# A change to a kernel

A Trainium2 kernel in raw Bass. Each change is traced through the code before it is run; then its result is given, and at the end why.

## The inputs

From the reference program:

~~~python
kernel_name = 'mk_seq_preln_d1_jaxref_r4_1b314d'
_drawn_inputs = setup_inputs
def setup_inputs(seed: int=0):
    np.random.seed(seed)
    _w = jnp.asarray
    def _L0_attn_setup():
        import jax, jax.numpy as jnp
        import numpy as np
        N_HEADS = 16
        DIM = 256
        HEAD_DIM = DIM // N_HEADS
        key = jax.random.key(seed)
        k1, k2, k3, k4, k5 = jax.random.split(key, 5)
        x = jax.random.normal(k1, (4, 512, DIM), dtype=jnp.float32)
        s_attn = 1.0 / np.sqrt(DIM)
        W_attn = jax.random.normal(k2, (DIM, 3 * DIM), dtype=jnp.float32) * s_attn
        b_attn = jax.random.normal(k3, (3 * DIM,), dtype=jnp.float32) * 0.02
        W_proj = jax.random.normal(k4, (DIM, DIM), dtype=jnp.float32) * s_attn
        b_proj = jax.random.normal(k5, (DIM,), dtype=jnp.float32) * 0.02
        return {'x': x, 'W_attn': W_attn, 'b_attn': b_attn, 'W_proj': W_proj, 'b_proj': b_proj}
    _L0_attn_in = _L0_attn_setup()
    def _L0_ffn_setup():
        import jax, jax.numpy as jnp
        import numpy as np
        def _bitlinear(x, w_latent):
            scale = jax.lax.stop_gradient(jnp.clip(jnp.mean(jnp.abs(w_latent), axis=1, keepdims=True), 1e-05, None))
            tern = jnp.clip(jnp.round(w_latent / scale), -1.0, 1.0)
            w = w_latent + jax.lax.stop_gradient(tern - w_latent)
            return x @ (w * scale).T
        key = jax.random.key(seed)
        ks = jax.random.split(key, 6)
        dim, hidden, rank = (256, 1024, 16)
        B, S = (4, 1024)
        x = jax.random.normal(ks[0], (B, S, dim), dtype=jnp.float32)
        w_fc = 0.02 * jax.random.normal(ks[1], (hidden, dim), dtype=jnp.float32)
        w_proj = 0.02 * jax.random.normal(ks[2], (dim, hidden), dtype=jnp.float32)
        u = 0.02 * jax.random.normal(ks[3], (hidden, rank), dtype=jnp.float32)
        v = 0.02 * jax.random.normal(ks[4], (rank, dim), dtype=jnp.float32)
        fast_b = jax.random.normal(ks[5], (rank, rank), dtype=jnp.float32)
        gate = jnp.float32(0.05)
        return {'x': x, 'fast_b': fast_b, 'w_fc': w_fc, 'w_proj': w_proj, 'u': u, 'v': v, 'gate': gate}
    _L0_ffn_in = _L0_ffn_setup()
    _d = {'L0_attn_x': _L0_attn_in['x'], 'L0_attn_W_attn': _L0_attn_in['W_attn'], 'L0_attn_b_attn': _L0_attn_in['b_attn'], 'L0_attn_W_proj': _L0_attn_in['W_proj'], 'L0_attn_b_proj': _L0_attn_in['b_proj'], 'L0_ffn_fast_b': _L0_ffn_in['fast_b'], 'L0_ffn_w_fc': _L0_ffn_in['w_fc'], 'L0_ffn_w_proj': _L0_ffn_in['w_proj'], 'L0_ffn_u': _L0_ffn_in['u'], 'L0_ffn_v': _L0_ffn_in['v'], 'L0_ffn_gate': _L0_ffn_in['gate']}
    _x0 = _d['L0_attn_x']
    _d['L0_attn_x'] = jax.random.normal(jax.random.fold_in(jax.random.key(seed), 1), (4, 2048, 256), dtype=_x0.dtype)
    del _x0
    return _d
def setup_inputs(seed=0):
    import zlib
    import numpy as np
    out = dict(_drawn_inputs(seed))
    spreads = {}
    factors = {'L0_attn_b_proj': 2.932, 'L0_ffn_fast_b': 8.0, 'L0_ffn_u': 8.0, 'L0_ffn_v': 8.0}
    for name, (base, spread) in spreads.items():
        noise = np.random.default_rng([zlib.crc32(name.encode()), seed]).standard_normal(out[name].shape)
        drawn = base * np.exp(spread * noise) if base else spread * noise
        out[name] = jnp.asarray(drawn.astype(out[name].dtype))
    for name, factor in factors.items():
        out[name] = (out[name] * factor).astype(out[name].dtype)
    return out
~~~

## The kernel

This version passes the check below. Parts that the changes do not touch are left out, as marked.

~~~python
from contextlib import ExitStack
import concourse.bass as bass
from concourse import mybir
F32 = mybir.dt.float32
F32R = mybir.dt.float32r
BF16 = mybir.dt.bfloat16
ALU = mybir.AluOpType
ACT = mybir.ActivationFunctionType
AX = mybir.AxisListType
P = 128
BATCH, SEQ, DIM = 4, 2048, 256
HEADS = 16
HD = DIM // HEADS
HID = 1024
RANK = 16
SCALE = 0.25
EPS = 1e-5
KD = DIM // P
KH = HID // P
CH = 512
TT = CH // P
NCH = SEQ // CH
GH = 4
GROUPS = HEADS // GH
UNITS = BATCH * GROUPS
KT = SEQ // P
VW = 32
PARTS = 2
MROWS = 2
NEG = -1e30
ROW = 64
Q_PART = [0, 1, 0]
K_PART = [0, 0, 1]
TERMS = len(Q_PART) * HD
PAIRS = GH // 2
BANKS = 3
RING = 6
SLOTS = 2
STEPS = [step for c in range(NCH) for step in
         [(c, 1, [(j, 0, 0, CH)]) for j in range(TT * c + 1)]
         + [(c, 1, [(TT * c + 1, P, 0, 3 * P), (TT * c + 3, 3 * P, 3 * P, P)]), (c, 2, [(TT * c + 2, 2 * P, 0, 2 * P)])]]
NS = len(STEPS)
CHUNK_END = [s + 1 for s in range(NS) if s + 1 == NS or STEPS[s + 1][0] > STEPS[s][0]]
CHUNK_START = [0] + CHUNK_END[:-1]
# ... lines 45 to 50 stand in the diff
MAXES = [item for c in range(NCH) for item in
         [(c, [(p, t, i, 0, CH)]) for p in range(PAIRS) for t in range(TT) for i in range(c)]
         + [(c, [(p, 3, c, 0, CH)]) for p in range(PAIRS)]
         + [(c, [(p, 2, c, 0, 3 * P), (p, 0, c, 3 * P, P)]) for p in range(PAIRS)]
         + [(c, [(p, 1, c, 2 * P * p, 2 * P) for p in range(PAIRS)])]]
NM = len(MAXES)
MAX_END = [k + 1 for k in range(NM) if k + 1 == NM or MAXES[k + 1][0] > MAXES[k][0]]
LEAD = 40
ROWS_BEHIND = 6
def vector_masks(pieces):
    return pieces[0][4] != pieces[-1][4]
def items_at(x):
    y = x + LEAD
    got = [("item", (y >= NM, y % NM))]
    for what, z in (("found", y - 1), ("rows", y - ROWS_BEHIND)):
        if z >= 0 and z % NM + 1 in MAX_END:
            got.append((what, (z >= NM, MAX_END.index(z % NM + 1))))
    return got
OPENING = [got for x in range(-LEAD, 0) for got in items_at(x)]
OPENED_ROWS = len([x for what, x in OPENING if what == "rows"])
# ... lines 71 to 86 stand in the diff
def chunk_ended(s, back):
    e = s - back + 1
    before = e <= 0
    e = e + NS if before else e
    return (before, CHUNK_END.index(e)) if e in CHUNK_END else None
def zero(n):
    return isinstance(n, int) and n == 0
def over_chunks(eng, body):
    total = BATCH * NCH
    for n in range(total):
        body(n, n // 2, n % 2, total - 1 - n)
def split_products(pe, out, stationary, moving, start, stop):
    (sh, sl), (mh, ml) = stationary, moving
    pe.matmul(out, sh, mh, start=start, stop=False)
    pe.matmul(out, sh, ml, start=False, stop=False)
    return pe.matmul(out, sl, mh, start=False, stop=stop)
class Tensors:
    def __init__(self, nc, ctx):
        self.nc, self.ctx = nc, ctx
    def sb(self, name, shape, dt=F32, side="left"):
        return self.ctx.enter_context(self.nc.sbuf_tensor(name, shape, dt, side=side))
    def ps(self, name, shape, dt=F32):
        return self.ctx.enter_context(self.nc.psum_tensor(name, shape, dt))
    def sem(self, name):
        return self.ctx.enter_context(self.nc.semaphore(name))
class LateWeights:
    def __init__(self, nc, ctx, sems):
        t = Tensors(nc, ctx)
        right = "right"
        self.fc, self.proj = t.sb("fc", [P, KH, DIM], side=right), t.sb("proj", [P, KD, HID], side=right)
# ... lines 117 to 131 left out
class Lead:
    def __init__(self, nc, ctx):
        t = Tensors(nc, ctx)
        self.norm = HalfNorm(t, "mlp")
        self.acc_sb = [t.sb(f"acc_sb{i}", [P, CH]) for i in range(2)]
        self.sums = [t.sb(f"sums{i}", [P, GH * CH // P]) for i in range(2)]
        self.recip = [t.sb(f"recip{i}", [P, GH * CH // P]) for i in range(2)]
        self.acc_copied, self.recip_done = t.sem("acc_copied"), t.sem("recip_done")
# ... lines 140 to 147 left out
    def take_rooms(self, nc, ctx):
        t = Tensors(nc, ctx)
        right = "right"
        self.o_t, self.xn = t.sb("o_t", [P, 2, KD, CH], F32R, side=right), t.sb("mxn", [P, TT, DIM], side=right)
        with ExitStack() as prep:
            self.late = LateWeights(nc, prep, ctx)
        o_in0, r_in0 = t.sb("o_in0", [P, KD, CH], side=right), t.sb("r_in0", [P, KD, CH], side=right)
        self.x, self.x1 = t.sb("mx0", [P, TT, DIM], side=right), t.sb("x10", [P, TT, DIM], side=right)
        self.xn_t = t.sb("mxn_t", [P, 2, KD, CH], F32R, side=right)
        self.o_in = [o_in0, t.sb("o_in1", [P, KD, CH], side=right)]
        self.r_in = [r_in0, t.sb("r_in1", [P, KD, CH], side=right)]
        self.ps_s = t.ps("ps_s", [P, BANKS, CH])
        self.ps_m = t.ps("ps_m", [P, 2 * SLOTS, CH])
        self.ps_acc = t.ps("ps_acc", [P, CH])
# ... lines 162 to 165 left out
def load_o(sp, scr, dst_o, dst_r, loaded, n):
    o_dram = scr["o"].rearrange("b (k g) (h e) (c s) -> k b c (g h) e s", k=KD, e=VW, s=CH)
    r_dram = scr["r"].rearrange("b (k g) h (c s) -> k b c (g h) s", k=KD, s=CH)
    at = bass.ts(n // NCH, 1), bass.ts(n % NCH, 1)
    for k in range(KD):
        rows = o_dram[k][at].rearrange("o i h e s -> (o i h) e s")[:, 0:HD]
        sp.dma_start(dst_o[:, k], rows).then_inc(loaded, 16)
        rows = r_dram[k][at].rearrange("o i h (x s) -> (o i h) x s", x=1)
        sp.dma_start(dst_r[:, k], rows.to_broadcast([KD * GH, HD, CH])).then_inc(loaded, 16)
# ... lines 175 to 181 left out
def fill(pe, w_o, bank, count):
    for _ in range(count):
        pe.matmul(bank, w_o[:, 0, 0, 0:P], w_o[:, 0].rearrange("p k d -> p (k d)"), start=True, stop=True, skip_group_check=True)
def store_acc(sp, scr, lead, n, c):
    sp.wait_ge(lead.acc_copied, NCH * n + c + 1)
    acc_sb, sums = lead.acc_sb[c % 2], lead.sums[c % 2]
# ... lines 188 to 190 left out
    dst = scr["o"].rearrange("b g r (c s) -> b g c r s", s=CH)[bass.ts(n // GROUPS, 1), bass.ts(n % GROUPS, 1), c]
# ... lines 192 to 201 left out
def add_bias(pool, x, b_o, loaded, done, uses):
    pool.wait_ge(loaded, 16 * uses)
    for tt in range(TT):
        last = pool.tensor_tensor(x[:, tt], x[:, tt], b_o[:], ALU.add)
    last.then_inc(done, 1)
def project(pe, lead, w_o, n, i):
    ps_o = lead.ps_m[:, i]
# ... lines 209 to 211 left out
    for tt in (2 * i, 2 * i + 1):
        for k in range(KD):
            last = split_products(pe, ps_o[:, (tt % 2) * DIM:(tt % 2 + 1) * DIM],
                                  [lead.o_t[:, a, k, tt * P:(tt + 1) * P] for a in range(2)],
                                  [w_o[:, a, k] for a in range(2)], k == 0, k == KD - 1)
    last.then_inc(lead.o_ready, 1)
def turn_xn(pe, lead, ident, n):
# ... lines 219 to 221 left out
    for k in range(KD):
        for tt in range(TT):
            last = pe.transpose(lead.ps_m[:, 2 + k, tt * P:(tt + 1) * P], lead.xn[:, tt, k * P:(k + 1) * P], ident[:])
# ... lines 225 to 227 left out
def residual(dve, lead, x, x1, n, i):
    dve.wait_ge(lead.xb_done, n + 1)
    dve.wait_ge(lead.o_ready, 2 * n + i + 1)
    dve.tensor_tensor(flat(x1, i), lead.ps_m[:, i], flat(x, i), ALU.add).then_inc(lead.x1_ready, 1)
# ... lines 232 to 324 left out
class Shared:
    def __init__(self, nc, ctx, first):
        t, f = Tensors(nc, ctx), Tensors(nc, first)
        self.w_qkv = f.sb("w_qkv", [P, 2, KD, 3 * DIM], F32R, side="right")
        self.qs = f.sb("qs0", [P, NCH, PAIRS, CH], F32R, side="right")
        self.ks = f.sb("ks0", [P, NCH, PAIRS, CH], F32R, side="right")
        self.vs = f.sb("vs0", [P, KT, GH, VW], side="right")
        self.v_in = t.sb("v_dense", [P, KT, GH * HD])
        self.probs = t.sb("probs", [P, RING, GH, CH])
        self.ones = t.sb("ones", [ROW, ROW])
        self.ident_half = t.sb("ident_half", [P, 2, P], BF16)
        self.mask_half = t.sb("mask_half", [P, 2, P], BF16)
        self.ones_set, self.fixed_in = t.sem("ones_set"), t.sem("fixed_in")
        self.stack_in = [[t.sem(f"stack_in{i}_{c}") for c in range(NCH)] for i in range(2)]
        self.v_loaded, self.v_ready = t.sem("v_loaded"), t.sem("v_spread")
# ... lines 340 to 342 left out
        self.parts = [self.probs[:, 2 * i:2 * i + 2].rearrange("p a m s -> p m a s").bitcast(F32R) for i in range(2)]
        self.v_out = [self.probs[:, 4 + i, 0:2].rearrange("p a (t d) -> p (a t) d", d=DIM) for i in range(2)]
STACKS = [(c, r, slot) for c in range(NCH) for r in range(2) for slot in range(len(Q_PART))]
def load_stack(sp, scr, qs, ks, loaded, n, c, r, slot):
    for dst, name, slots in ((qs, "q", Q_PART), (ks, "k", K_PART)):
        src = scr[name].rearrange("b a (g p r d) (c s) -> b g a c r d p s", p=PAIRS, r=2, d=HD, s=CH)
        from_ = src[n // GROUPS, n % GROUPS, slots[slot], c, r]
        to = ROW * r + slot * HD
# ... lines 351 to 354 left out
def store_chunk(sp, scr, sh, n):
    u = n % 2
    for m in range(4):
        sp.wait_ge(sh.l_done, 4 * n + m + 1)
        dst = (scr["q"] if m < KD else scr["k"]).rearrange("b a (f d) (c s) -> b f c d a s", f=KD, s=CH)
# ... lines 360 to 364 left out
def spread_v(pool, sh, vs):
    pool.tensor_copy(vs[:, :, :, 0:HD], sh.v_in[:].rearrange("p j (h d) -> p j h d", d=HD)).then_inc(sh.v_ready, 1)
def load_ones(act, sh, ks):
    for r in range(2):
        for a in range(MROWS):
            row = ROW * r + TERMS + a
            act.dma_start(ks[row:row + 1].bitcast(F32).rearrange("o c p (x e) -> o (c p x) e", e=ROW), sh.ones[:]).then_inc(sh.fixed_in, 16)
FIXED = 2 * MROWS + 2 * 2 * 2
PRELOAD, PRELOADED = 8, 4
def build_qkv(nc, io, keep, scr, sh):
    with ExitStack() as ctx:
# ... lines 376 to 378 left out
        xn_t = [t.sb(f"xn_t{i}", [P, 2, KD, CH], F32R) for i in range(2)]
# ... lines 380 to 392 left out
        v_ready, v_copied, l_done = t.sem("v_ready"), sh.v_copied, sh.l_done
# ... lines 394 to 400 left out
        def _(sp):
# ... lines 402 to 410 left out
            for r in range(2):
                for half in range(2):
                    for dst, src in ((sh.ident_half, keep["ident_h"]), (sh.mask_half, keep["mask_h"])):
                        sp.dma_start(dst[ROW * r:ROW * (r + 1), half], src[ROW * half:ROW * (half + 1), :]).then_inc(sh.fixed_in, 16)
            sp.wait_ge(sh.ones_set, 1)
            load_ones(sp, sh, sh.ks)
            def body(n, used, u, left):
                if left > 0:
                    store_chunk(sp, scr, sh, n)
                for stack in STACKS[PRELOADED * max(0, n - PRELOAD):PRELOADED * max(0, n - PRELOAD + 1)]:
# ... lines 421 to 425 left out
                    load_stack(sp, scr, sh.qs, sh.ks, sh.stack_in[0], 0, *stack)
            over_chunks(sp, body)
        @block.gpsimd
        def _(pool):
# ... lines 430 to 432 left out
            pool.affine_select(out=keep["ident"][:], in_=keep["ident"][:], compare_op=ALU.not_equal, fill=1.0,
                               base=0, pattern=[[-1, P]], channel_multiplier=1)
            pool.affine_select(out=keep["mask"][:, 2 * P:], in_=keep["mask"][:, 2 * P:], compare_op=ALU.is_ge, fill=NEG,
# ... lines 436 to 445 left out
        def _(dve):
            def normalise(n, used, u):
                dve.wait_ge(x_in[u], 16 * (used + 1))
                if not (isinstance(n, int) and n < 2):
# ... lines 450 to 464 left out
            def body(n, used, u, left):
# ... lines 466 to 469 left out
                if not zero(used):
# ... lines 471 to 476 left out
                for i in range(2):
                    dve.wait_ge(v_ready, 2 * n + i + 1)
# ... lines 479 to 482 left out
                if n == 0:
                    dve.wait_ge(w_o_loaded, 16)
                    split(keep["w_o"], w_o_in[:], 3)
            over_chunks(dve, body)
        @block.scalar
        def _(act):
# ... lines 489 to 491 left out
            def body(n, used, u, left):
# ... lines 493 to 499 left out
                for m in range(4):
                    act.wait_ge(qk_ready, 4 * n + m + 1)
                    if m == 0 and not zero(used):
# ... lines 503 to 507 left out
        def _(pe):
            def transposes(n, u):
# ... lines 510 to 512 left out
                if not zero(n):
                    pe.wait_ge(xt_split, KD * n)
                for k in range(KD):
                    for tt in range(TT):
                        last = pe.transpose(ps_t[:, k, tt * P:(tt + 1) * P], xn[u][:, tt, k * P:(k + 1) * P], keep["ident"][:])
                    last.then_inc(xt_ready, 1)
            transposes(0, 0)
            def body(n, used, u, left):
# ... lines 521 to 525 left out
                for m in range(4):
                    if not zero(n):
# ... lines 528 to 534 left out
                for i in range(2):
                    if not zero(n):
                        pe.wait_ge(v_copied, 2 * (n - 1) + i + 1)
                    for s in range(2):
                        tt = 2 * i + s
                        for k in range(KD):
                            last = split_products(pe, ps_v[:, i, s * DIM:(s + 1) * DIM],
                                                  [xn_t[u][:, a, k, tt * P:(tt + 1) * P] for a in range(2)],
                                                  [sh.w_qkv[:, a, k, 2 * DIM:3 * DIM] for a in range(2)],
                                                  k == 0, k == KD - 1)
                    last.then_inc(v_ready, 1)
            over_chunks(pe, body)
def build_attention(nc, io, keep, scr, sh, lead):
    with ExitStack() as ctx:
        t = Tensors(nc, ctx)
        qs = [sh.qs, t.sb("qs1", [P, NCH, PAIRS, CH], F32R)]
        ks = [sh.ks, t.sb("ks1", [P, NCH, PAIRS, CH], F32R)]
        vs = [sh.vs, t.sb("vs1", [P, KT, GH, VW])]
        probs, ident_half, mask_half, stack_in = sh.probs, sh.ident_half, sh.mask_half, sh.stack_in
        maxes = [t.sb(f"maxes{i}", [P, 2, PAIRS, TT, NCH]) for i in range(2)]
        neg_max = [t.sb(f"neg_max{i}", [P, 2, PAIRS * TT]) for i in range(2)]
        max_parts = [t.sb(f"max_parts{i}", [P, 2, MROWS, PAIRS * TT], F32R) for i in range(2)]
        sums_masked = t.sb("sums_masked", [P, 4, 3 * P])
        max_rows = [t.sb(f"max_rows{i}", [MROWS * GH * TT, P], F32R) for i in range(2)]
        late = lead.late
        ps_s, ps_m, ps_acc = lead.ps_s, lead.ps_m, lead.ps_acc
        ring_filled, ring_taken = t.sem("ring_filled"), t.sem("ring_taken")
        taken_passed, probs_masked = t.sem("taken_passed"), t.sem("probs_masked")
        pv_done, loads_passed = t.sem("pv_done"), t.sem("loads_passed")
        slot_filled, slot_freed = t.sem("slot_filled"), t.sem("slot_freed")
# ... lines 565 to 567 left out
        acc_copied, acc_stored, recip_stored = lead.acc_copied, lead.acc_stored, lead.recip_stored
# ... lines 569 to 573 left out
        def uses(n, u, by):
            return by * (n // 2 + 1) if isinstance(n, int) else by // 2 * (n + 2 - u)
        def halves(n, c):
            return 2 * n + c // 2
        def early(n, c):
            return isinstance(n, int) and NCH * n + c < 2
        def ended(s, back, n, first):
            at = chunk_ended(s, back)
            return None if at is None or (at[0] and first) else (n - 1 if at[0] else n, at[1])
        def taken(n, k):
            return OPENED_ROWS + USES * n + k + 1
        def scores_taken(n, s, last):
            kinds = [(what, x) for what, x in order(s, last) if what in ("bank", "rows")]
            return taken(n, ring_uses(s, last) + kinds.index(("bank", banks_of(s) - 1)))
        def unit_of(x, n, u):
            return n + 1 if x[0] else n, 1 - u if x[0] else u, x[1]
        @block.sync
        def _(sp):
            first_load = PV_BEHIND + 2
# ... lines 593 to 599 left out
            def store_rows(u, c, copied):
                sp.wait_ge(ring_taken, copied)
                for r in range(2):
                    for a in range(MROWS):
                        dst = qs[u][ROW * r + TERMS + a:ROW * r + TERMS + a + 1, c].rearrange("o p (t q) -> o (p t) q", q=P)
                        row = (r * MROWS + a) * PAIRS * TT
# ... lines 606 to 611 left out
            for what, x in OPENING:
                if what == "rows":
                    opened += 1
                    store_rows(0, x[1], opened)
            def body(n, u, first, last):
# ... lines 617 to 619 left out
                for s in range(NS):
                    for what, x in order(s, last):
                        if what == "rows":
                            store_rows(*unit_of(x, n, u)[1:], taken(n, k))
                        k += what in ("bank", "rows")
                    if at := ended(s, PV_BEHIND + 1, n, first):
                        store_acc(sp, scr, lead, *at)
                    if at := ended(s, PV_BEHIND + 8, n, first):
                        store_recip(sp, scr, lead, *at)
                    if not last and first_load <= s < first_load + len(STACKS):
                        load_stack(sp, scr, qs[1 - u], ks[1 - u], stack_in[1 - u], n + 1, *STACKS[s - first_load])
                    if not last and s == first_load:
                        sp.wait_ge(sh.v_ready, n + 1)
                        load_v(sp, scr, sh, n + 1)
                    if last and s == LOADS_AT:
                        sp.wait_ge(ring_filled, OPENED_ROWS + USES * n)
                        sp.wait_ge(pv_done, NS * n)
# ... lines 637 to 651 left out
        def _(pool):
            pool.memset(vs[1][:], 1.0).then_inc(sh.ones_set, 1)
            pool.wait_ge(sh.ones_set, 3)
            def await_(n, sem, value, passed):
                if isinstance(n, int):
# ... lines 657 to 665 left out
            def mask(n, s, last):
                c, heads, blocks = STEPS[s]
                await_(n, ring_taken, scores_taken(n, s, last), taken_passed)
                rooms = probs[:, s % RING, 0:banks_of(s)].rearrange("p b (x q) -> p (b x) q", x=heads)
                for j, q0, col, width in blocks:
                    tile = rooms[:, :, col:col + P]
                    pool.affine_select(out=tile, in_=tile, compare_op=ALU.is_ge, fill=0.0, base=0,
                                       pattern=[[0, GH], [1, P]], channel_multiplier=-1).then_inc(probs_masked, 1)
            for what, x in OPENING:
                if what == "found":
                    split_max(0, x[1])
            def body(n, u, first, last):
                for s in range(NS):
                    for what, x in order(s, last):
                        if what == "found":
                            unit, _, c = unit_of(x, n, u)
                            split_max(unit, c)
                    if s in DIAGONALS:
# ... lines 684 to 688 left out
                    if not last and s == SPREAD_AT:
                        pool.wait_ge(sh.v_loaded, 16 * (n + 2))
                        if not first:
                            pool.wait_ge(pv_done, NS * n)
                        spread_v(pool, sh, vs[1 - u])
                if last:
                    scale_o(pool, lead.o_in[1], lead.r_in[1], lead.o_loaded[1], lead.o_scaled, 1)
            over_units(pool, body)
        @block.scalar
        def _(act):
            load_ones(act, sh, ks[1])
            def copy_rows(n, c, filled, k):
                act.wait_ge(ring_filled, filled)
                if not early(n, c):
                    act.wait_ge(rows_in[c % 2], 16 * 2 * MROWS * halves(n, c))
                act.copy(max_rows[c % 2][:], ps_s[0:MROWS * GH * TT, k % BANKS, 0:P]).then_inc(ring_taken, 1)
            def copy_acc(n, c):
                act.wait_ge(pv_done, NS * n + CHUNK_END[c])
                if not early(n, c):
                    act.wait_ge(acc_stored[c % 2], 16 * halves(n, c))
                    act.wait_ge(lead.sums_in[c % 2], 16 * GH * halves(n, c))
                act.copy(lead.acc_sb[c % 2][:], ps_acc[:]).then_inc(acc_copied, 1)
            opened = 0
            for what, x in OPENING:
                if what == "rows":
                    copy_rows(0, x[1], opened + 1, opened)
                    opened += 1
            def body(n, u, first, last):
                k = 0
                for s in range(NS):
                    if not first or s >= RING:
                        act.wait_ge(pv_done, NS * n + s - RING + 1)
                    for what, x in order(s, last):
                        if what == "bank":
                            if first and s == 0 and x == 0:
                                for i in range(2):
# ... lines 725 to 731 stand in the diff
                            copy_rows(unit, c, taken(n, k), k)
                            k += 1
                    if at := ended(s, PV_BEHIND, n, first):
                        copy_acc(*at)
                    if last and s == O_HIGH_AT:
                        copy_high(act, lead.o_t, lead.o_in[0], lead.o_scaled, lead.o_copied, 0)
                if last:
                    lead.norm.take_root(act, 0)
                    copy_acc(n, NCH - 1)
            over_units(act, body)
        @block.vector
        def _(dve):
            def reduce_max(n, k):
                c, pieces = MAXES[k]
                slot = k % SLOTS
                dve.wait_ge(slot_filled, NM * n + k + 1)
                if not vector_masks(pieces):
                    (p, tt, i, _, width) = pieces[0]
                    pairs = slice(p, pieces[-1][0] + 1)
                    banks = ps_m[:, 2 * slot:2 * slot + 2].rearrange("q r (p x) -> q r p x", x=width)
                    last = dve.tensor_reduce(maxes[c % 2][:, :, pairs, tt, i], banks, AX.X, ALU.max)
                else:
                    if NM * n + k > 0:
                        dve.wait_ge(slot_freed, NM * n + k)
                    for x, (p, tt, i, col, width) in enumerate(pieces):
                        for r in range(2):
                            last = dve.tensor_tensor_reduce(sums_masked[:, 2 * x + r, 0:width], ps_m[:, 2 * slot + r, col:col + width],
                                                            keep["mask"][:, 3 * P - width:], 1.0, NEG, ALU.add, ALU.max,
                                                            maxes[c % 2][:, r, p, tt, i:i + 1])
                last.then_inc(slot_freed, 1)
            def find_max(n, c):
                dve.wait_ge(slot_freed, NM * n + MAX_END[c])
# ... lines 764 to 770 left out
            def ternary(w, a, s, tiles, width, scaled, done):
                mean, half, minus_half = s[:, 0], s[:, 1], s[:, 2]
                link(dve.tensor_reduce(mean, w[:], AX.X, ALU.add, apply_absolute_value=True))
                link(dve.tensor_scalar(mean, mean, 1.0 / width, 1e-5, ALU.mult, ALU.max))
                dve.tensor_scalar(half, mean, 0.5, None, ALU.mult)
                link(dve.tensor_scalar(minus_half, mean, -0.5, None, ALU.mult))
                for dst, bound, side in ((a, half, ALU.is_gt), (w, minus_half, ALU.is_lt)):
# ... lines 778 to 784 left out
            def take_low():
                dve.wait_ge(late.low_turned, 1)
                for half in range(2):
                    dve.tensor_copy(late.u_t[:, half * CH:(half + 1) * CH], ps_m[0:RANK, half, :])
                dve.tensor_copy(late.fast_t[:], ps_m[0:RANK, 2, 0:RANK]).then_inc(late.low_taken, 1)
# ... lines 790 to 793 left out
            def take_low_factor():
                dve.wait_ge(late.g_ready, 1)
                dve.tensor_scalar(late.g_mat[:], ps_m[0:RANK, 3, 0:DIM], late.gate[:, 0:1], None, ALU.mult).then_inc(late.g_taken, 1)
            def take_w1():
                for x in range(2 * KD):
                    k, half = x // 2, slice(x % 2 * CH, (x % 2 + 1) * CH)
                    dve.wait_ge(late.w1_ready, x + 1)
                    dve.tensor_copy(keep["w1"][:, 0, k, half], ps_m[:, x]).then_inc(late.w1_high, 1)
                    dve.wait_ge(late.w1_high, x + 1)
                    dve.tensor_tensor(keep["w1"][:, 1, k, half], ps_m[:, x], keep["w1"][:, 0, k, half].bitcast(F32),
                                      ALU.subtract).then_inc(late.w1_taken, 1)
            def take_w2():
                for x in range(KH // 2):
                    dve.wait_ge(late.w2_ready, x + 1)
                    dve.tensor_copy(keep["w2"][:, 2 * x:2 * x + 2].rearrange("p k d -> p (k d)"), ps_m[:, x]).then_inc(late.w2_taken, 1)
                dve.wait_ge(late.s_ready, 1)
                dve.tensor_copy(keep["s_out"][:].rearrange("p (k d) -> p k d", d=P),
                                ps_m[:, 2, 0:DIM].rearrange("p (k d) -> p k d", d=P)).then_inc(late.s_taken, 1)
            for what, x in OPENING:
                if what == "item":
                    reduce_max(0, x[1])
                elif what == "found":
                    find_max(0, x[1])
            def body(n, u, first, last):
                for s in range(NS):
                    for what, x in order(s, last):
                        if what == "item":
                            unit, _, k = unit_of(x, n, u)
                            reduce_max(unit, k)
                        elif what == "found":
                            unit, _, c = unit_of(x, n, u)
                            find_max(unit, c)
                    if at := ended(s, PV_BEHIND + 6, n, first):
                        invert_sums(dve, lead, *at)
                    if last and s == TERNARY_AT:
                        dve.wait_ge(late.fc_in, 16)
                        ternary(late.fc, late.fc_a, late.fc_s, KH, DIM, True, late.fc_done)
                        take_low()
                        take_low_factor()
                        dve.wait_ge(late.proj_in, 16)
                        ternary(late.proj, late.proj_a, late.proj_s, KD, HID, False, late.proj_done)
                        take_scales()
                    if last and s == W1_AT:
                        take_w1()
                    if last and s == W2_AT:
                        take_w2()
                    if last and s == PROJECT_AT:
                        copy_low(dve, lead.o_t, lead.o_in[0], lead.o_copied, lead.o_split, 0)
                        for i in range(2):
                            residual(dve, lead, lead.x, lead.x1, 0, i)
                        lead.norm.variance(dve, 0)
                if last:
                    lead.norm.normalise(dve, lead.x1, lead.xn, 0).then_inc(lead.xn_ready, 1)
            over_units(dve, body)
        @block.tensor
        def _(pe):
            def form_max(n, par, k):
                c, pieces = MAXES[k]
                slot = k % SLOTS
                if not (isinstance(n, int) and NM * n + k < SLOTS):
                    pe.wait_ge(slot_freed, NM * n + k - SLOTS + 1)
                if k in [0] + MAX_END:
                    pe.wait_ge(stack_in[par][c], uses(n, par, 16 * STACK))
                for p, tt, i, col, width in pieces:
                    for r in range(2):
                        rows = slice(ROW * r, ROW * r + TERMS)
                        last = pe.matmul(ps_m[:, 2 * slot + r, col:col + width], qs[par][rows, c, p, tt * P:(tt + 1) * P],
                                         ks[par][rows, i, p, 0:width], start=True, stop=(i < c or vector_masks(pieces)), skip_group_check=True)
                    if i == c and not vector_masks(pieces):
                        for half in range(2):
                            for r in range(2):
                                rows = slice(ROW * r, ROW * (r + 1))
                                last = pe.matmul(ps_m[:, 2 * slot + r, col + width - P:col + width], ident_half[rows, half],
                                                 mask_half[rows, half], start=False, stop=(half == 1), skip_group_check=True)
                last.then_inc(slot_filled, 1)
            def turn_rows(n, c, k):
                pe.wait_ge(max_parted, 2 * NCH * n + 2 * (c + 1))
                pe.transpose(ps_s[0:MROWS * GH * TT, k % BANKS, 0:P],
                             max_parts[c % 2][:].bitcast(F32).rearrange("p r a x -> p (r a x)"), keep["ident"][:]).then_inc(ring_filled, 1)
            def await_bank(n, k, first):
                if k >= BANKS:
                    pe.wait_ge(ring_taken, taken(n, k - BANKS))
                elif not first:
                    pe.wait_ge(ring_taken, taken(n, -1 - (USES - 1 - k) % BANKS))
                elif k < OPENED_ROWS:
                    pe.wait_ge(ring_taken, k + 1)
            def scores(n, u, s, bank, k):
                c, heads, blocks = STEPS[s]
                if n == 1 and s == 0 and bank == 0:
# ... lines 883 to 917 stand in the diff
                for m in range(KH):
                    pe.transpose(ps_m[0:RANK, m // 4, (m % 4) * P:(m % 4 + 1) * P], late.u_in[:, m, :], keep["ident"][:])
                pe.transpose(ps_m[0:RANK, 2, 0:RANK], late.fast[:], keep["ident"][0:RANK, 0:RANK]).then_inc(late.low_turned, 1)
            def low_factor():
                pe.wait_ge(late.low_taken, 1)
                pe.matmul(ps_m[0:RANK, 3, 0:DIM], late.fast_t[:], late.v_in[:], start=True, stop=True).then_inc(late.g_ready, 1)
            def form_w1(x):
                pe.wait_ge(late.g_taken, 1)
                pe.wait_ge(late.fc_done, 1)
                k, half = x // 2, x % 2
                pe.matmul(ps_m[:, x], late.g_mat[:, k * P:(k + 1) * P], late.u_t[:, half * CH:(half + 1) * CH],
                          start=True, stop=False, skip_group_check=True)
                for m in range(4):
                    last = pe.matmul(ps_m[:, x, m * P:(m + 1) * P], late.fc_a[:, 4 * half + m, k * P:(k + 1) * P], keep["ident"][:],
                                     start=False, stop=True, skip_group_check=True)
                last.then_inc(late.w1_ready, 1)
            def form_w2(x):
                pe.wait_ge(late.proj_done, 1)
                pe.wait_ge(late.w1_taken, x + 1)
                for m in (2 * x, 2 * x + 1):
                    for k in range(KD):
                        col = (m % 2) * DIM + k * P
                        last = pe.transpose(ps_m[:, x, col:col + P], late.proj_a[:, k, m * P:(m + 1) * P], keep["ident"][:])
                last.then_inc(late.w2_ready, 1)
            def turn_scales():
                pe.wait_ge(late.rows_made, 1)
                pe.wait_ge(late.w2_taken, 3)
                for k in range(KD):
                    last = pe.transpose(ps_m[:, 2, k * P:(k + 1) * P], late.scale_rows[:, k], keep["ident"][:])
                last.then_inc(late.s_ready, 1)
            MASKS = sum(len(STEPS[i][2]) for i in DIAGONALS)
            pe.wait_ge(sh.fixed_in, 16 * FIXED)
            opened = 0
            for what, x in OPENING:
                if what == "item":
                    form_max(0, 0, x[1])
                    if x[1] >= LEAD - FILLED_ITEMS:
                        fill(pe, keep["w_o"], ps_acc[:], 3)
                elif what == "rows":
                    turn_rows(0, x[1], opened)
                    opened += 1
            def body(n, u, first, last):
                k = 0
                for s in range(NS):
                    for what, x in order(s, last):
                        if what == "bank":
                            await_bank(n, k, first)
                            scores(n, u, s, x, k)
                            k += 1
                        elif what == "item":
                            form_max(*unit_of(x, n, u))
                        elif what == "rows":
                            unit, _, c = unit_of(x, n, u)
                            await_bank(n, k, first)
# ... lines 972 to 982 stand in the diff
                        turn_low(n)
                    if last and s == G_AT:
                        low_factor()
                    if last and W1_AT <= s < W1_AT + 2 * KD:
                        form_w1(s - W1_AT)
                    if last and W2_AT <= s < W2_AT + KH // 2:
                        form_w2(s - W2_AT)
                    if last and s == S_AT:
                        turn_scales()
                    if last and s == PROJECT_AT:
                        pe.wait_ge(late.w2_taken, 4)
                        for i in range(2):
# ... lines 995 to 1001 stand in the diff
CHUNKS = BATCH * NCH
TURN_AT = 3
DVE_SQUARES = 6
PROJECTED = (1, 4)
HALF_FOLLOWS = (2, 5)
ROOT_BEHIND = 6
def build_mlp(nc, io, keep, scr, lead):
    with ExitStack() as ctx:
        t = Tensors(nc, ctx)
        o_in, r_in = lead.o_in, lead.r_in
        x, x1 = [lead.x, t.sb("mx1", [P, TT, DIM])], [lead.x1, t.sb("x11", [P, TT, DIM])]
        xn, o_t, xn_t, norm = lead.xn, lead.o_t, lead.xn_t, lead.norm
        relu = t.sb("relu", [P, KH, CH])
        square = t.sb("square", [P, KH, CH])
        hid = t.sb("hid", [P, 2, KH, CH], F32R)
        y_sb = t.sb("y_sb", [P, TT, DIM])
        y = [t.sb(f"y{i}", [P, TT, DIM]) for i in range(2)]
        ps_h, ps_t, ps_y = lead.ps_s[:, 0:2], lead.ps_m[:, 2:4], [lead.ps_s[:, 2], lead.ps_acc[:]]
        o_loaded, x_loaded, xb_done = lead.o_loaded, lead.x_loaded, lead.xb_done
        turned, turned_copied, turned_split = lead.turned, lead.turned_copied, lead.turned_split
        o_scaled, o_copied, o_split = lead.o_scaled, lead.o_copied, lead.o_split
        o_ready, x1_ready, xn_ready = lead.o_ready, lead.x1_ready, lead.xn_ready
        hid_ready, relu_done = t.sem("hid_ready"), t.sem("relu_done")
        dve_squared, act_squared = t.sem("dve_squared"), t.sem("act_squared")
        high_done, low_done = t.sem("high_done"), t.sem("low_done")
        y_ready, y_scaled, y_done = t.sem("y_ready"), t.sem("y_scaled"), t.sem("y_done")
        y_stored = [t.sem(f"y_stored{i}") for i in range(2)]
        block = ctx.enter_context(nc.Block())
        y_dram = io["out"].rearrange("b (c t p) d -> (b c) p t d", c=NCH, p=P)
        uses = BATCH * NCH // 2
        @block.sync
        def _(sp):
# ... lines 1034 to 1058 left out
        def _(pool):
# ... lines 1060 to 1077 left out
        def _(dve):
# ... lines 1079 to 1116 left out
        def _(act):
# ... lines 1118 to 1141 left out
        def _(pe):
            def second_layer(n, i, tiles):
                if n > 0 and 0 in tiles:
                    pe.wait_ge(y_scaled, 2 * (n - 1) + i + 1)
                for m in tiles:
                    pe.wait_ge(low_done, KH * n + m + 1)
                    for tt in (2 * i, 2 * i + 1):
                        for a in range(2):
                            last = pe.matmul(ps_y[i][:, (tt % 2) * DIM:(tt % 2 + 1) * DIM], hid[:, a, m, tt * P:(tt + 1) * P],
                                             keep["w2"][:, m], start=(m == 0 and a == 0 and tt % 2 == 0),
                                             stop=(m == KH - 1 and a == 1), skip_group_check=True)
                if KH - 1 in tiles:
                    last.then_inc(y_ready, 1)
            for n in range(CHUNKS):
                pe.wait_ge(turned_split, KD * (n + 1))
                for m in range(KH):
# ... lines 1158 to 1163 left out
                    if m in PROJECTED and n + 1 < CHUNKS:
                        project(pe, lead, keep["w_o"], n + 1, PROJECTED.index(m))
# ... lines 1166 to 1170 left out
def build_layer(nc, io):
    with ExitStack() as ctx:
        t = Tensors(nc, ctx)
        keep = {
            "w_o": t.sb("w_o", [P, 2, KD, DIM], F32R),
# ... lines 1176 to 1223 left out
~~~

## The check

Each version is built for the chip and then run in the instruction-level simulator with its race detector on. The run must end, and the outputs must be finite and agree with the reference within bounds. A version can fail by a data race, a semaphore race, a deadlock, NaN or inf, wrong values, a read of memory that it has not written, or a refusal by the build. The simulator fills memory that was never written with NaN and refuses most reads of bytes that still belong to an earlier tile. The race detector takes semaphore waits and drains, with what follows from them, as order. Queue order serves between TensorE's matmuls and transposes, except in the row-tile case below; on another engine it does not order a compute instruction's write after an earlier compute instruction's read, whatever the distance. It also counts as data races, when nothing orders them, two engines on one PSUM bank and 32-partition quadrant, reads included; two matmuls from different row tiles of one tiling mode into one bank and quadrant; and two Pool instructions in which different Q7 cores both read or both write the same 16 partitions, the cores being counted from each operand's start partition. A wait on an engine's compute instruction covers its earlier compute instructions. Most reads of SBUF or PSUM bytes last written under another tensor's name are refused, padding included.

## Change 1, to the kernel above

~~~diff
--- before.py
+++ after.py
@@ -45,6 +45,7 @@
 DIAGONALS = [s for s, (c, _, blocks) in enumerate(STEPS) if blocks[0][0] >= TT * c]
 ND = len(DIAGONALS)
 PV_BEHIND = 3
+HALF = CH // 2
 SPREAD_AT = 12
 def banks_of(s):
     return GH // STEPS[s][1]
@@ -71,16 +72,18 @@
 def order(s, last):
     x = sum(banks_of(i) // 2 for i in range(s))
     if banks_of(s) == 4:
-        got = [("bank", 0), ("bank", 1), *items_at(x), ("values", (0,)), ("bank", 2), ("bank", 3), *items_at(x + 1), ("values", (1,))]
+        got = [("bank", 0), *items_at(x), ("bank", 1), ("values", None), ("bank", 2), *items_at(x + 1), ("bank", 3)]
     else:
-        got = [("bank", 0), ("bank", 1), ("values", (0, 1)), *items_at(x)]
+        got = [("bank", 0), *items_at(x), ("values", None), ("bank", 1)]
     return [(what, y) for what, y in got if not (last and what in ("item", "found", "rows") and y[0])]
-def halves_of(s):
-    blocks = STEPS[s][2]
-    j, q0, col, width = blocks[0]
-    if len(blocks) > 1:
-        return [blocks[:1], blocks[1:]]
-    return [[(j, q0, col, width // 2)], [(j, q0 + width // 2, col + width // 2, width // 2)]]
+def bank_parts(s, bank):
+    pair, half = (bank // 2, bank % 2) if banks_of(s) == 4 else (bank, 0)
+    got = []
+    for j, q0, col, width in STEPS[s][2]:
+        lo, hi = max(col, half * HALF), min(col + width, (half + 1) * HALF)
+        if lo < hi:
+            got.append((j, q0 + lo - col, lo - half * HALF, hi - lo))
+    return pair, half, got
 def ring_uses(s, last):
     return len([what for i in range(s) for what, _ in order(i, last) if what in ("bank", "rows")])
 USES = ring_uses(NS, False)
@@ -725,7 +728,12 @@
                                     act.wait_ge(sh.parts_stored[i], 16 * 4 * BATCH * NCH // 2)
                                     act.wait_ge(sh.v_stored[i], 16 * BATCH * NCH // 2)
                             act.wait_ge(ring_filled, taken(n, k))
-                            act.activation(probs[:, s % RING, x], ps_s[:, k % BANKS], ACT.Exp).then_inc(ring_taken, 1)
+                            pair, half, _ = bank_parts(s, x)
+                            if banks_of(s) == 4:
+                                room = probs[:, s % RING, 2 * pair:2 * pair + 2, half * HALF:(half + 1) * HALF]
+                            else:
+                                room = probs[:, s % RING, pair].rearrange("p (r q) -> p r q", r=2)
+                            act.activation(room, ps_s[:, k % BANKS].rearrange("p (r q) -> p r q", r=2), ACT.Exp).then_inc(ring_taken, 1)
                             k += 1
                         elif what == "rows":
                             unit, _, c = unit_of(x, n, u)
@@ -883,35 +891,32 @@
                     pe.wait_ge(sh.fixed_in, 16 * (FIXED + 2 * MROWS))
                 if s in CHUNK_START and bank == 0:
                     pe.wait_ge(rows_in[c % 2], 16 * 2 * MROWS * (halves(n, c) + 1))
-                for x in range(heads):
-                    p, r = (bank + 2 * x) // 2, bank % 2
-                    rows = slice(ROW * r, ROW * r + TERMS + MROWS)
-                    for j, q0, col, width in blocks:
-                        at = CH // heads * x + col
+                p, _, pieces = bank_parts(s, bank)
+                for j, q0, col, width in pieces:
+                    for r in range(2):
+                        rows = slice(ROW * r, ROW * r + TERMS + MROWS)
+                        at = HALF * r + col
                         last = pe.matmul(ps_s[:, k % BANKS, at:at + width], ks[u][rows, j // TT, p, j % TT * P:(j % TT + 1) * P],
                                          qs[u][rows, c, p, q0:q0 + width], start=True, stop=True, skip_group_check=True)
                 last.then_inc(ring_filled, 1)
-            def values(n, u, s, halves, last_unit):
+            def values(n, u, s, last_unit):
                 c, heads, blocks = STEPS[s]
-                if 0 in halves:
-                    if s == 0:
-                        pe.wait_ge(sh.v_ready, n + 1)
-                    if s in DIAGONALS:
-                        before = sum(len(STEPS[i][2]) for i in DIAGONALS if i <= s)
-                        pe.wait_ge(probs_masked, MASKS * n + before)
-                    else:
-                        pe.wait_ge(ring_taken, scores_taken(n, s, last_unit))
-                    if s in CHUNK_START and not (zero(n) and c == 0):
-                        pe.wait_ge(acc_copied, NCH * n + c)
-                pieces = blocks if halves == (0, 1) else halves_of(s)[halves[0]]
-                for j, q0, col, width in pieces:
+                if s == 0:
+                    pe.wait_ge(sh.v_ready, n + 1)
+                if s in DIAGONALS:
+                    before = sum(len(STEPS[i][2]) for i in DIAGONALS if i <= s)
+                    pe.wait_ge(probs_masked, MASKS * n + before)
+                else:
+                    pe.wait_ge(ring_taken, scores_taken(n, s, last_unit))
+                if s in CHUNK_START and not (zero(n) and c == 0):
+                    pe.wait_ge(acc_copied, NCH * n + c)
+                for j, q0, col, width in blocks:
                     for h in range(GH):
-                        at = h // banks_of(s) * (CH // heads) + col
+                        at = h % heads * HALF + col
                         last = pe.matmul(ps_acc[h * VW:(h + 1) * VW, q0:q0 + width], vs[u][:, j, h],
-                                         probs[:, s % RING, h % banks_of(s), at:at + width],
-                                         start=(j == 0 and 0 in halves), stop=(s + 1 in CHUNK_END), skip_group_check=True)
-                if 1 in halves:
-                    last.then_inc(pv_done, 1)
+                                         probs[:, s % RING, h // heads, at:at + width],
+                                         start=(j == 0), stop=(s + 1 in CHUNK_END), skip_group_check=True)
+                last.then_inc(pv_done, 1)
             def turn_low(n):
                 pe.wait_ge(slot_freed, NM * (n + 1))
                 pe.wait_ge(late.low_in, 16 * 4)
@@ -972,11 +977,11 @@
                             turn_rows(unit, c, k)
                             k += 1
                         elif what == "values" and s >= PV_BEHIND:
-                            values(n, u, s - PV_BEHIND, x, last)
+                            values(n, u, s - PV_BEHIND, last)
                         elif what == "values" and not first:
-                            values(n - 1, 1 - u, NS + s - PV_BEHIND, x, False)
+                            values(n - 1, 1 - u, NS + s - PV_BEHIND, False)
                         elif what == "values":
-                            fill(pe, keep["w_o"], ps_acc[:], 2)
+                            fill(pe, keep["w_o"], ps_acc[:], 4)
                     if last and s in FILLED_STEPS:
                         fill(pe, keep["w_o"], ps_m[:, 3], 2)
                     if last and s == LOW_AT:
@@ -995,7 +1000,7 @@
                             project(pe, lead, keep["w_o"], 0, i)
                 if last:
                     for s in range(NS - PV_BEHIND, NS):
-                        values(n, u, s, (0, 1), True)
+                        values(n, u, s, True)
                     pe.wait_ge(late.s_taken, 1)
                     turn_xn(pe, lead, keep["ident"], 0)
             over_units(pe, body)
~~~

### Trace

1. The hunks in order.
- A constant `HALF = 256` is added.
- `order` moves `items_at` between banks and gives one `("values", None)` per step. `halves_of` becomes `bank_parts(s, bank)`.
- ACT exponentiates one `ps_s` bank into a two-run view of `probs`, as `[P, 2, 256]`.
- `scores` fills a bank from `bank_parts` with a loop over `r`, touching `ps_s`, `ks`, `qs` and `ring_filled`.
- `values` loses its halves and touches `ps_acc`, `probs` and `pv_done`.
- The body's calls follow, and `fill` goes from 2 to 4 per `values` entry.

2. Geometry of `bank_parts` with four banks. Banks 0..3 give (pair, half) = (0,0), (0,1), (1,0), (1,1).
- A full block `(j, 0, 0, 512)` gives `(j, 0, 0, 256)` for half 0 and `(j, 256, 0, 256)` for half 1.
- The diagonal step with blocks `(4c+1, 128, 0, 384)` and `(4c+3, 384, 384, 128)` gives `(4c+1, 128, 0, 256)` for half 0. Half 1 gets `(4c+1, 384, 0, 128)` and `(4c+3, 384, 128, 128)`.
- All 512 columns of each bank are written: 256 at `HALF * r` for each `r`.

With two banks, `(4c+2, 256, 0, 256)` stays whole in half 0 and fills 0..255 and 256..511 for r = 0, 1. No unwritten column reaches ACT.

3. Do the heads land where `values` reads them? ACT with four banks writes `probs[:, s % RING, 2 * pair:2 * pair + 2, half * HALF:(half + 1) * HALF]`, so r = 0, 1 go to heads 2·pair and 2·pair+1. `values` reads `h // heads` = h at `col`, which agrees. With two banks, pair p holds r in columns 256r; `values` reads `h // 2` at `h % 2 * 256 + col`, which agrees. The mask's view `p b (x q) -> p (b x) q` with x = 2 gives 4 tiles of 256 columns and slices `col:col + P`, one per head. The values would be right.

4. ACT operand legality: input `[P, 2, 256]` from PSUM in fp32, output `[P, 2, 256]` in SBUF with the second dim a step inside the partition. Dim 0 remains the partition, so it is legal.

5. Could the new order stall the ring? The counts of "bank" and "rows" per step do not change, only their positions, and PE, ACT, SP and Pool all derive indices from `order`. `scores_taken` looks up `("bank", banks_of(s) - 1)`, which is 3 or 1 and is present in both lists. In step s, PE emits `values` for s-3. It waits on ring uses of step s-3, all issued by PE earlier. ACT at step s waits `pv_done` for step s-6, whose values PE issues in step s-3. No cycle appears. `reduce_max` on DVE and `form_max` on PE still meet in MAXES order.

6. The removed waits in `values`: those guarded by `0 in halves` now run unconditionally once per step, and the increment of `pv_done` runs once per step, as before. `start=(j == 0)` holds at the first step of each chunk. There each head writes its own 32-partition quadrant of `ps_acc`, over 512 columns, in one matmul, so no start clears another head's partial sum.

7. `fill` with 4 instead of 2: full-array matmuls into `ps_acc` when `first` and s < 3. Formerly four-bank steps carried two `values` entries of 2 each, now one of 4. They still precede the first real `values`, on the same queue, and nothing reads the bank before the start at j = 0.

8. The scores matmuls. The new loop is
`for r in range(2): rows = slice(ROW * r, ROW * r + TERMS + MROWS)`
with output `ps_s[:, k % BANKS, at:at + width]`, `at = HALF * r + col`. TERMS = 48 and MROWS = 2, so the operands are rows 0..49 for r = 0 and rows 64..113 for r = 1. Each has K = 50, so they lie in 64-row tiles at row 0 and row 64. The output is 128 partitions, all four quadrants. For the first call (n = 0, s = 0, bank 0, k = 0), `bank_parts` gives one piece, `(0, 0, 0, 256)`:
- matmul A: row tile 0, bank 0, columns 0..255, partitions 0..127;
- matmul B: row tile 64, bank 0, columns 256..511, partitions 0..127.

Question: what keeps A and B apart? They are adjacent on PE. No semaphore wait or drain stands between them, and `ring_filled` is incremented only after the loop. The columns are disjoint, but the hazard goes by bank and quadrant. The Trainium skill's PSUM page states that two TensorE writes from different row tiles of one tiling mode into one bank and quadrant collide, with an error or silently wrong sums. Queue order does not serve across row tiles, and the check names this pair as a data race.

9. Did the earlier form have the same pairing? There `p, r = (bank + 2 * x) // 2, bank % 2` kept r fixed within a bank, even with heads = 2, where only p changed. Neighbouring row tiles went to neighbouring banks. `form_max` does likewise with `ps_m[:, 2 * slot + r, ...]`, and its `ident_half` and `mask_half` products also use `ROW * r` with bank `2 * slot + r`. So the previous placement respected the rule and the new one breaks it.

10. Is it every bank? A middle diagonal bank, c = 1, half 1, has pieces (5, 384, 0, 128) and (7, 384, 128, 128), giving r = 0, 1, 0, 1 into one bank: three adjacent changes of row tile. The last step with heads = 2 does r = 0, 1 in each of its two banks. The pairing is present in every call of `scores`.

11. Across ring uses, `await_bank` waits `ring_taken` for k-3, so ACT has read the bank before its reuse. That edge orders PE against ACT. It does nothing inside one bank's fill.

12. Weighing: layout, masks, counts and waits stay consistent, so wrong values, a hang or unwritten reads are not expected. The build has no evident ground for refusal. The one fault is certain on every schedule and is met at the first `scores` call after the opening: two row tiles write `ps_s` bank 0 in all quadrants with nothing ordering them. The forecast is a data race on a PSUM bank.

Verdict before the run: it fails with a data race (chance of passing: 4 in 100).

### Result

The version failed with a data race.

~~~text
PsumBankConflict: PSUM bank conflict (core 0): PE WRITE(ps_s) and the earlier PE WRITE(ps_s) both use PSUM bank 0, partitions 0-31, and nothing orders them: the earlier instruction is PE instruction #1075 and engine PE is only synchronized with PE instructions through #1051. PSUM collision: two Tensor Engine matmuls from different row tiles (stationary operands at SBUF partitions 0 and 64, tiling mode 64x128) write the same PSUM bank quadrant (partitions 0-127 and 0-127) without ordering. The PE array runs different row tiles of one tiling mode concurrently; on trn2 this is NRT error 1004 (PSUM_COLLISION) at 4 or more fp32 columns per matmul and silently wrong sums at 1-2 columns.
Prior Instruction I-13538 :  PE Matmult wait:S[rows_in0]>=64 out=[dt.float32@ps_s_set:[[1536, 128], [1, 256]]] in=[dt.float32r@qs0_set:[[4096, 50], [1, 256]], dt.float32r@ks0_set:[[4096, 50], [1, 128]]] start_tensor_calc=True stop_tensor_calc=True tile_size=(64, 128) tile_position=(0, 0) 
Current Instruction I-13539 :  PE Matmult out=[dt.float32@ps_s_set+256:[[1536, 128], [1, 256]]] in=[dt.float32r@qs0_set+262144:[[4096, 50], [1, 256]], dt.float32r@ks0_set+262144:[[4096, 50], [1, 128]]] start_tensor_calc=True stop_tensor_calc=True tile_size=(64, 128) tile_position=(64, 0)  update:S[ring_filled]++1
~~~

## Trying a fix

Step 8 found it: its matmuls A and B are I-13538 and I-13539, tile positions (0, 0) and (64, 0), at ps_s offsets 0 and 256 of bank 0, with no order after PE #1051. Each bank needs one fixed r, holding both pairs.

~~~diff
--- before.py
+++ after.py
@@ -78,5 +78,5 @@
     return [(what, y) for what, y in got if not (last and what in ("item", "found", "rows") and y[0])]
 def bank_parts(s, bank):
-    pair, half = (bank // 2, bank % 2) if banks_of(s) == 4 else (bank, 0)
+    r, half = bank % 2, bank // 2
     got = []
     for j, q0, col, width in STEPS[s][2]:
@@ -84,5 +84,5 @@
         if lo < hi:
             got.append((j, q0 + lo - col, lo - half * HALF, hi - lo))
-    return pair, half, got
+    return r, half, got
 def ring_uses(s, last):
     return len([what for i in range(s) for what, _ in order(i, last) if what in ("bank", "rows")])
@@ -729,10 +729,10 @@
                                     act.wait_ge(sh.v_stored[i], 16 * BATCH * NCH // 2)
                             act.wait_ge(ring_filled, taken(n, k))
-                            pair, half, _ = bank_parts(s, x)
+                            r, half, _ = bank_parts(s, x)
                             if banks_of(s) == 4:
-                                room = probs[:, s % RING, 2 * pair:2 * pair + 2, half * HALF:(half + 1) * HALF]
+                                room = probs[:, s % RING].rearrange("p (m r) q -> p m r q", r=2)[:, :, r, half * HALF:(half + 1) * HALF]
                             else:
-                                room = probs[:, s % RING, pair].rearrange("p (r q) -> p r q", r=2)
-                            act.activation(room, ps_s[:, k % BANKS].rearrange("p (r q) -> p r q", r=2), ACT.Exp).then_inc(ring_taken, 1)
+                                room = probs[:, s % RING, 0:2, r * HALF:(r + 1) * HALF]
+                            act.activation(room, ps_s[:, k % BANKS].rearrange("p (m q) -> p m q", m=2), ACT.Exp).then_inc(ring_taken, 1)
                             k += 1
                         elif what == "rows":
@@ -892,9 +892,9 @@
                 if s in CHUNK_START and bank == 0:
                     pe.wait_ge(rows_in[c % 2], 16 * 2 * MROWS * (halves(n, c) + 1))
-                p, _, pieces = bank_parts(s, bank)
+                r, _, pieces = bank_parts(s, bank)
+                rows = slice(ROW * r, ROW * r + TERMS + MROWS)
                 for j, q0, col, width in pieces:
-                    for r in range(2):
-                        rows = slice(ROW * r, ROW * r + TERMS + MROWS)
-                        at = HALF * r + col
+                    for p in range(PAIRS):
+                        at = HALF * p + col
                         last = pe.matmul(ps_s[:, k % BANKS, at:at + width], ks[u][rows, j // TT, p, j % TT * P:(j % TT + 1) * P],
                                          qs[u][rows, c, p, q0:q0 + width], start=True, stop=True, skip_group_check=True)
~~~

Every scores bank now has one row tile, so queue order serves inside it; reuse still waits for ring_taken. Four-bank steps send pairs 0 and 1 to heads r and 2 + r, one half each. Two-bank steps write rooms 0 and 1 at column 256r, exactly where values reads. Counts and order stay the same. The remaining risks are the strided activation output view and a fault hidden behind the first collision; both look small. Chance of passing: 88 in 100.

The patched version passed the check.

The run confirms that one row tile per `scores` bank clears the collision, and that the strided activation output passes; the patched version was not run on a chip. It cures the fault and adds no wait. "Each bank needs one fixed r" is too strong: with `r` as the outer loop, a semaphore wait between the two row tiles would also serve. The patch gives up having both row tiles side by side in one bank; the half-query banks, the new `order` and the undivided `values` stay.

## Why change 1 failed

The rule that decides the case is on the skill's PSUM page: matmuls from different row tiles of one tiling mode must not write one bank and quadrant unordered. Before the change, `p, r = (bank + 2 * x) // 2, bank % 2` gave each `ps_s` bank a single row tile. Between ring uses k and k - 3, whose r can differ, `await_bank` waits for `ring_taken`.

A chip would be harmed: the pieces are 128 or 256 columns wide, and the page gives error 1004 from 4 columns up.

The trace in hindsight. The forecast of the trace was right, and step 8 decided it. Steps 9 to 11 hold as well: the older `bank % 2` kept one row tile per bank, and the wait on `ring_taken` orders only successive fills. The failing run stopped at the first `scores` pair, so it tested nothing beyond. The patched version passed with the same `order`, the same `values` and the fills of step 7, which bears out steps 5 to 7. The layout of steps 2 and 3 agrees with the printed code. The patched version keeps the pieces of `bank_parts` and puts each head in the same place in `probs`, so its run bears out those parts; it changes which heads share a `ps_s` bank, so no run tested that part as it stood.

To carry over. When a change repacks matmul outputs so that more than one matmul writes a PSUM bank and quadrant, check whether any two of them come from different row tiles of one tiling mode, as operands at SBUF partitions 0 and 64 do here, and what orders those two; disjoint columns and queue order do not separate them.
